# Two layers of gated cross-attention with top-two mixture-of-experts feed-forward

A Trainium2 kernel in Tile, and a series of changes to it. Each change is traced through the code, then its result is given.

For each of two layers the kernel runs cross-attention over four batches, routes every token to its two best experts, and adds the gated expert outputs back into `x_sb`. TensorE does the projections, scores, sums and transposes in PSUM banks, ScalarE the exponentials and affine steps, VectorE the reductions and routing arithmetic, and GpSimd many of the memsets, the iotas and the indirect DMAs. A `Routing` object per group of two batches scatters normalised rows into a DRAM buffer of `xgs`; a `Blocks` object loads 16 blocks of those rows, applies the experts, and scatters results into `yks` for `combine`. PE, ACT and DVE keep the written order of the code, and the tile framework derives semaphore waits from overlapping reads and writes of tiles and from the reuse of slots. Constants such as `eTs`, `m_pads` and `fill` own one slot each, while working tiles rotate through the slots of their tag.

## The inputs

The reference program's inputs, by name, type and shape:

~~~text
x: float32 [4, 512, 128]
ctx_1024: float32 [4, 77, 128]
itok_BxS_8_8191: int32 [4, 512]
itok_BxS2_1_8191: int32 [4, 77]
mask_BxSxS2_if1: int32 [4, 512, 77]
g_xattn: float32 [2]
g_ffn: float32 [2]
L0_xattn_Wq: float32 [128, 128]
L0_xattn_Wk: float32 [128, 128]
L0_xattn_Wv: float32 [128, 128]
L0_xattn_Wo: float32 [128, 128]
L0_xattn_bo: float32 [128]
L0_ffn_w_router: float32 [128, 8]
L0_ffn_w1: float32 [8, 128, 512]
L0_ffn_b1: float32 [8, 512]
L0_ffn_w2: float32 [8, 512, 128]
L0_ffn_b2: float32 [8, 128]
L1_xattn_W_q: float32 [128, 128]
L1_xattn_W_k: float32 [128, 128]
L1_xattn_W_v: float32 [128, 128]
L1_xattn_W_o: float32 [128, 128]
L1_ffn_gate_w: float32 [8, 128]
L1_ffn_w1: float32 [512, 8, 128]
L1_ffn_b1: float32 [8, 512]
L1_ffn_w2: float32 [128, 8, 512]
L1_ffn_b2: float32 [8, 128]
~~~

## The kernel

This version passes the check below.

~~~python
from contextlib import ExitStack
import concourse.bass as bass
import concourse.tile as tile
from concourse import mybir
from concourse._compat import with_exitstack
from concourse.masks import make_identity
F32 = mybir.dt.float32
I32 = mybir.dt.int32
BF16 = mybir.dt.bfloat16
AF = mybir.ActivationFunctionType
ALU = mybir.AluOpType
AX = mybir.AxisListType
P = 128
B, S, D = 4, 512, 128
KV = 77
H, HD = 16, 8
NT = S // P
E, F = 8, 512
NC = F // P
HB = 4
EPS = 1e-5
MASKED = -3e38
INV_SQRT_HD = 1.0 / (HD ** 0.5)
SLOPES = [(2.0 ** (-8.0 / H)) ** i for i in range(1, H + 1)]
CAP = B * S // 2
REGION = 2048
UNUSED = CAP
NFULL, NTAIL = 7, 9
MARKS = CAP // P
NBLK = NFULL + NTAIL
W2_AT, B1_AT, B2_AT = F, 2 * F, 2 * F + NC
WROW = 2 * F + NC + D
BIG = 1000.0
PAY = D + 2
SPARE = NFULL * 256 + NTAIL * P
@with_exitstack
def flamingo_kernel(ctx: ExitStack, tc: tile.TileContext, a: dict, out: bass.AP):
    nc = tc.nc
    PSUM = bass.MemoryType.PSUM
    ENG = mybir.EngineType
    const = ctx.enter_context(tc.tile_pool(name="const", bufs=1))
    wpool = ctx.enter_context(tc.tile_pool(name="weights", bufs=1))
    act = ctx.enter_context(tc.tile_pool(name="act", bufs=2))
    small = ctx.enter_context(tc.tile_pool(name="small", bufs=2))
    blk = ctx.enter_context(tc.tile_pool(name="blk", bufs=2))
    keep = ctx.enter_context(tc.tile_pool(name="keep", bufs=2))
    dram = ctx.enter_context(tc.tile_pool(name="dram", bufs=1, space=bass.MemoryType.DRAM))
    ps_mm = ctx.enter_context(tc.tile_pool(name="ps_mm", bufs=6, space=PSUM))
    ps_o = ctx.enter_context(tc.tile_pool(name="ps_o", bufs=1, space=PSUM))
    ctx.enter_context(tc.manual_schedule(engines={ENG.PE, ENG.Activation, ENG.DVE}))
    def bank():
        return ps_mm.tile([P, 512], F32, tag="mm", name="mm")
    def load(name, shape, src, dtype=F32, eng=None):
        t = wpool.tile(shape, dtype, tag=name, name=name)
        (eng or nc.sync).dma_start(out=t, in_=src)
        return t
    x_sb = [wpool.tile([P, NT, D], F32, tag=f"x{b}", name=f"x{b}") for b in range(B)]
    def load_x(b):
        nc.sync.dma_start(out=x_sb[b], in_=a["x"][b].rearrange("(t p) d -> p t d", p=P))
    load_x(0)
    ctxT = load("ctxT", [P, B * KV], a["ctxT"], eng=nc.scalar)
    W = [{}, {}]
    for l in range(2):
        W[l]["wk"] = load(f"wk{l}", [P, 2, D], a[f"wk{l}"], eng=nc.scalar)
        W[l]["wq"] = load(f"wq{l}", [P, 2, D], a[f"wq{l}"], eng=nc.scalar)
        if l == 0:
            wv = load("wv", [P, 2 * D], a["wv"], eng=nc.scalar)
            gates = wpool.tile([P, 4], F32, tag="gates", name="gates")
            nc.scalar.dma_start(out=gates[:, 0:2], in_=a["g_xattn"].partition_broadcast(P))
            nc.scalar.dma_start(out=gates[:, 2:4], in_=a["g_ffn"].partition_broadcast(P))
        W[l]["wo"] = load(f"wo{l}", [D, D], a[f"wo{l}"])
        W[l]["router"] = load(f"router{l}", [D, E], a[f"router{l}"])
        if l == 0:
            load_x(1)
            bo = wpool.tile([P, D], F32, tag="bo", name="bo")
            nc.sync.dma_start(out=bo, in_=a["bo"].partition_broadcast(P))
    load_x(2)
    load_x(3)
    qpos_i = load("qpos_i", [P, B * NT], a["qpos"], dtype=I32)
    kpos_i = wpool.tile([P, B * KV], I32, tag="kpos_i", name="kpos_i")
    nc.sync.dma_start(out=kpos_i, in_=a["kpos"].partition_broadcast(P))
    msk_i, mskT_i = [], []
    for b in range(B):
        msk_i.append(load(f"msk{b}", [P, NT, KV], a["mask"][b].rearrange("(t p) k -> p t k", p=P), dtype=I32))
        mskT_i.append(load(f"mskT{b}", [KV, S], a["maskT"][b], dtype=I32))
    ident = const.tile([P, P], F32, tag="ident", name="ident")
    make_identity(nc, ident)
    mhalf = const.tile([P, NT], F32, tag="mhalf", name="mhalf")
    nc.gpsimd.memset(mhalf, -0.5)
    def counted(name, shape, pattern, base=0, channel_multiplier=0, dtype=F32):
        t = const.tile(shape, dtype, tag=name, name=name)
        nc.gpsimd.iota(
            t, pattern=pattern, base=base, channel_multiplier=channel_multiplier,
            allow_small_or_imprecise_dtypes=True,
        )
        return t
    prow = counted("prow", [P, 1], [[0, 1]], channel_multiplier=1, dtype=I32)
    slot_i = const.tile([P, 2], I32, tag="slot_i", name="slot_i")
    nc.vector.tensor_scalar(slot_i[:, 0:1], prow, 15, None, ALU.bitwise_and)
    nc.vector.tensor_scalar(slot_i[:, 1:2], prow, 4, 1, ALU.arith_shift_right, ALU.bitwise_and)
    slot = const.tile([P, 2], F32, tag="slot", name="slot")
    nc.vector.tensor_copy(slot, slot_i)
    row_r = const.tile([P, 1], F32, tag="row_r", name="row_r")
    row_p = const.tile([P, 1], F32, tag="row_p", name="row_p")
    nc.vector.tensor_scalar(row_r, slot[:, 0:1], float(HD), None, ALU.is_equal)
    nc.vector.tensor_scalar(row_p, slot[:, 0:1], float(HD + 1), None, ALU.is_equal)
    base_slope = const.tile([P, 1], F32, tag="base_slope", name="base_slope")
    for g in range(HB):
        nc.vector.memset(base_slope[32 * g : 32 * g + 32, :], SLOPES[4 * g])
    k_scale, k_ones, k_slope = [], [], []
    for w in range(2):
        own = const.tile([P, 1], F32, tag=f"own{w}", name=f"own{w}")
        nc.vector.tensor_scalar(own, slot[:, 1:2], float(w), None, ALU.is_equal)
        t = const.tile([P, 1], F32, tag=f"k_scale{w}", name=f"k_scale{w}")
        nc.vector.tensor_scalar(t, own, INV_SQRT_HD, None, ALU.mult)
        k_scale.append(t)
        t = const.tile([P, 1], F32, tag=f"k_ones{w}", name=f"k_ones{w}")
        nc.vector.tensor_tensor(t, own, row_r, ALU.mult)
        k_ones.append(t)
        t = const.tile([P, 2], F32, tag=f"k_slope{w}", name=f"k_slope{w}")
        nc.vector.tensor_tensor(own, own, row_p, ALU.mult)
        nc.vector.tensor_tensor(own, own, base_slope, ALU.mult)
        for h in range(2):
            nc.vector.tensor_scalar(t[:, h : h + 1], own, SLOPES[2 * h + w] / SLOPES[0], None, ALU.mult)
        k_slope.append(t)
    ones_pat = const.tile([KV + 1, HB, 32], F32, tag="ones_pat", name="ones_pat")
    nc.vector.memset(ones_pat, 0.0)
    for j in range(HB):
        nc.vector.memset(ones_pat[:, j, j * HD : (j + 1) * HD], 1.0)
    eTs = []
    for i in range(8):
        t = const.tile([KV + 1, S], F32, tag=f"eT{i}", name=f"eT{i}")
        eTs.append(t)
    m_pads = []
    for i in range(2):
        t = const.tile([P, NT, 2, P], F32, tag=f"m_pad{i}", name=f"m_pad{i}")
        nc.vector.memset(t, 0.0)
        m_pads.append(t)
    kbs = []
    for l in range(2):
        kbs.append(const.tile([P, 2, 2, B, KV], F32, tag=f"kb{l}", name=f"kb{l}"))
    def keys(l):
        for h in range(2):
            ps = bank()
            nc.tensor.matmul(ps[:, : B * KV], lhsT=W[l]["wk"][:, h, :], rhs=ctxT, start=True, stop=True)
            for w in range(2):
                kb = kbs[l][:, h, w].rearrange("p b k -> p (b k)")
                nc.scalar.activation(
                    kb, ps[:, : B * KV], AF.Identity, bias=k_ones[w][:, 0:1], scale=k_scale[w][:, 0:1]
                )
                if l == 1:
                    nc.vector.scalar_tensor_tensor(kb, kpos, k_slope[w][:, h : h + 1], kb, ALU.mult, ALU.add)
    vbs = [const.tile([KV, 2, HB, HB, 32], F32, tag=f"vb{b}", name=f"vb{b}") for b in range(B)]
    def values(b):
        vb = vbs[b]
        nc.gpsimd.memset(vb, 0.0)
        ps = bank()
        nc.tensor.matmul(ps[:KV, : 2 * D], lhsT=ctxT[:, b * KV : (b + 1) * KV], rhs=wv, start=True, stop=True)
        v = ps[:KV, : 2 * D].rearrange("k (lg j d) -> k lg j d", j=HB, d=HD)
        o = vb.rearrange("k l g j c -> k (l g) j c")
        for j in range(HB):
            nc.vector.tensor_copy(o[:, :, j, j * HD : (j + 1) * HD], v[:, :, j, :])
    class Norm:
        def __init__(self, b):
            self.x = x_sb[b]
        def stats(self):
            x = self.x
            mv = small.tile([P, NT, 2], F32, tag="mv", name="mv", bufs=3)
            for t in range(NT):
                st = small.tile([P, 6], F32, tag="st", name="st", bufs=3)
                nc.vector.bn_stats(st, x[:, t, :])
                nc.vector.bn_aggr(mv[:, t, :], st)
            self.rstd = small.tile([P, NT], F32, tag="rstd", name="rstd", bufs=3)
            nc.gpsimd.tensor_scalar(self.rstd, mv[:, :, 1], EPS, None, ALU.add)
            nc.gpsimd.tensor_tensor(self.rstd, self.rstd, mhalf, ALU.pow)
            self.mv = mv
        def shift(self):
            self.nmr = small.tile([P, NT], F32, tag="nmr", name="nmr", bufs=3)
            nc.vector.scalar_tensor_tensor(self.nmr, self.mv[:, :, 0], -1.0, self.rstd, ALU.mult, ALU.mult)
        def norm(self, xn):
            self.xn = xn
            for t in range(NT):
                nc.scalar.activation(
                    xn[:, t, :D], self.x[:, t, :], AF.Identity, bias=self.nmr[:, t : t + 1],
                    scale=self.rstd[:, t : t + 1],
                )
        def turned(self):
            self.ps = bank()
            for t in range(NT):
                nc.tensor.transpose(self.ps[:, t * P : (t + 1) * P], self.xn[:, t, :D], ident)
            self.xnT = act.tile([P, S], F32, tag="xnT", name="xnT", bufs=3)
            nc.scalar.copy(self.xnT, self.ps)
    class Attention:
        def __init__(self, l, b):
            self.l, self.b = l, b
            self.qa, self.eT, self.ps = {}, {}, None
        def stats(self):
            self.norm = Norm(self.b)
            self.norm.stats()
            if self.l == 1:
                b = self.b
                self.sq = small.tile([P, NT, 2, 8], F32, tag="sq", name="sq")
                nc.gpsimd.tensor_tensor(
                    self.sq.rearrange("p t a x -> p t (a x)"),
                    qpos[:, b * NT : (b + 1) * NT].unsqueeze(2).to_broadcast([P, NT, H]),
                    slopes.unsqueeze(1).to_broadcast([P, NT, H]),
                    ALU.mult,
                )
        def turn(self):
            self.norm.shift()
            self.norm.norm(act.tile([P, NT, D], F32, tag="xn", name="xn"))
            if self.l == 0:
                x = x_sb[self.b]
                nc.gpsimd.tensor_tensor(x, x, gbo.unsqueeze(1).to_broadcast([P, NT, D]), ALU.add)
        def turned(self):
            self.norm.turned()
        def query(self):
            self.q = []
            for h in range(2):
                ps = bank()
                nc.tensor.matmul(ps, lhsT=W[self.l]["wq"][:, h, :], rhs=self.norm.xnT, start=True, stop=True)
                q = act.tile([P, S], F32, tag=f"q{h}", name=f"q{h}")
                nc.scalar.activation(q, ps, AF.Identity, bias=row_p[:, 0:1])
                self.q.append(q)
            self.mx = small.tile([P, NT, 2, 8], F32, tag="mx", name="mx")
        def scores(self, t):
            l, b = self.l, self.b
            ps = [bank() for _ in range(HB)]
            view = [p[:, : 4 * KV].rearrange("p (a w k) -> p a w k", a=2, w=2) for p in ps]
            if l == 1:
                for g in range(HB):
                    nc.tensor.matmul(
                        ps[g][:, : 4 * KV],
                        lhsT=ident16,
                        rhs=msk[b][:, t, :].unsqueeze(1).to_broadcast([P, 4, KV]),
                        start=True,
                        stop=False,
                    )
            for h in range(2):
                for g in range(HB):
                    rows = slice(32 * g, 32 * g + 32)
                    nc.tensor.matmul(
                        view[g][:, h],
                        lhsT=self.q[h][rows, t * P : (t + 1) * P],
                        rhs=kbs[l][rows, h, :, b, :],
                        start=(l == 0),
                        stop=(l == 0 or h == 1),
                    )
            for g in range(HB):
                nc.vector.tensor_reduce(self.mx[:, t, :, 2 * g : 2 * g + 2], view[g], AX.X, ALU.max)
        def lower(self):
            pad = m_pads[(self.l * B + self.b) % 2]
            self.pad = pad
            to = pad.rearrange("p t a (x i) -> p (t a) x i", i=16)[:, :, :, HD]
            mx = self.mx.rearrange("p t a x -> p (t a) x")
            if self.l == 0:
                nc.vector.tensor_scalar(to, mx, -1.0, None, ALU.mult)
            else:
                sq = self.sq.rearrange("p t a x -> p (t a) x")
                nc.vector.tensor_tensor(mx, mx, sq, ALU.subtract)
                nc.vector.scalar_tensor_tensor(to, mx, -1.0, sq, ALU.mult, ALU.subtract)
        def lowered(self):
            for h in range(2):
                ps = bank()
                for t in range(NT):
                    nc.tensor.transpose(ps[:, t * P : (t + 1) * P], self.pad[:, t, h, :], ident)
                qa = act.tile([P, S], F32, tag=f"qa{h}", name=f"qa{h}")
                nc.vector.tensor_tensor(qa, ps, self.q[h], ALU.add)
                self.qa[h] = qa
        def exps(self, j):
            l, b, h, w = self.l, self.b, j // 2, j % 2
            ps = [bank() for _ in range(HB)]
            if l == 1:
                for g in range(HB):
                    nc.tensor.matmul(ps[g][:KV, :], lhsT=ident16[:KV, :KV], rhs=mskT[b], start=True, stop=False)
            for g in range(HB):
                rows = slice(32 * g, 32 * g + 32)
                nc.tensor.matmul(
                    ps[g][:KV, :], lhsT=kbs[l][rows, h, w, b, :], rhs=self.qa[h][rows, :],
                    start=(l == 0), stop=True,
                )
            self.eT[j] = [eTs[4 * (j % 2) + g] for g in range(HB)]
            for g in range(HB):
                nc.scalar.activation(self.eT[j][g][:KV, :], ps[g][:KV, :], AF.Exp)
        def sums(self, j):
            if j == 0:
                self.o = ps_o.tile([P, S], F32, tag="o", name="o")
            for g in range(HB):
                nc.tensor.matmul(
                    self.o[g * 32 : (g + 1) * 32, :], lhsT=vbs[self.b][:, self.l, g, j, :],
                    rhs=self.eT[j][g][:KV, :], start=(j == 0), stop=(j == HB - 1),
                )
        def dens(self, j):
            n = KV + self.l
            if j == 0:
                self.den = ps_o.tile([P, S], F32, tag="den", name="den")
            for g in range(HB):
                nc.tensor.matmul(
                    self.den[g * 32 : (g + 1) * 32, :], lhsT=ones_pat[:n, j, :],
                    rhs=self.eT[j][g][:n, :], start=(j == 0), stop=(j == HB - 1),
                )
        def den_out(self):
            self.den_sb = act.tile([P, S], F32, tag="den_sb", name="den_sb", bufs=1)
            nc.scalar.copy(self.den_sb, self.den)
            self.oT = act.tile([P, S], F32, tag="oT", name="oT", bufs=1)
            nc.scalar.copy(self.oT, self.o)
        def invert(self):
            ps = bank()
            for t in range(NT):
                ts = slice(t * P, (t + 1) * P)
                nc.tensor.transpose(ps[:, ts], self.den_sb[:, ts], ident)
            rden = small.tile([P, NT, H], F32, tag="rden", name="rden")
            nc.vector.reciprocal(rden, ps.rearrange("p (t h d) -> p t h d", t=NT, d=HD)[:, :, :, 0])
            self.rden = act.tile([P, NT * H, HD], F32, tag="rdens", name="rdens", bufs=1)
            nc.scalar.copy(self.rden, rden.rearrange("p t h -> p (t h)").unsqueeze(2).to_broadcast([P, NT * H, HD]))
        def ratio(self):
            ps = bank()
            for t in range(NT):
                ts = slice(t * P, (t + 1) * P)
                nc.tensor.transpose(ps[:, ts], self.rden[:, t * H : (t + 1) * H, :].rearrange("p h d -> p (h d)"), ident)
            nc.vector.tensor_tensor(self.oT, self.oT, ps, ALU.mult)
        def finish(self):
            x = x_sb[self.b]
            ps = bank()
            for t in range(NT):
                ts = slice(t * P, (t + 1) * P)
                nc.tensor.matmul(ps[:, ts], lhsT=self.oT[:, ts], rhs=W[self.l]["wo"], start=True, stop=True)
            xf = x.rearrange("p t d -> p (t d)")
            nc.vector.scalar_tensor_tensor(xf, ps, gates[:, self.l : self.l + 1], xf, ALU.mult, ALU.add)
    class Routing:
        def __init__(self, l, group):
            self.l, self.group = l, group
            self.carry = None
            self.scatters = []
        def stats(self, b):
            self.b = b
            self.norm = Norm(b)
            self.norm.stats()
        def turn(self):
            self.norm.shift()
            self.rows = act.tile([P, 2, NT, PAY], F32, tag="rows", name="rows", bufs=3)
            self.norm.norm(self.rows[:, 0])
            nc.gpsimd.tensor_copy(self.rows[:, 1, :, :D], self.rows[:, 0, :, :D])
            nc.gpsimd.tensor_copy(self.rows[:, :, :, D + 1], pair_at[:, self.b % 2])
        def turned(self):
            self.norm.turned()
        def logits(self):
            ps = bank()
            lg = ps[:, : NT * E].rearrange("p (t e) -> p t e", e=E)
            for t in range(NT):
                nc.tensor.matmul(
                    lg[:, t, :], lhsT=self.norm.xnT[:, t * P : (t + 1) * P], rhs=W[self.l]["router"],
                    start=True, stop=True,
                )
            self.d = self.sm("d")
            r1 = self.sm("r1", (P, NT))
            nc.vector.tensor_reduce(r1, lg, AX.X, ALU.max)
            nc.vector.tensor_tensor(self.d, lg, self.wide(r1), ALU.subtract)
            self.p = self.sm("p")
            nc.scalar.activation(self.p, self.d, AF.Exp)
        def sm(self, name, shape=(P, NT, E)):
            return small.tile(list(shape), F32, tag=name, name=name, bufs=2)
        def wide(self, v):
            return v.unsqueeze(2).to_broadcast([P, NT, E])
        def first(self, q, n):
            s, c = self.sm(f"s{n}"), self.sm(f"c{n}", (P, NT))
            nc.vector.scalar_tensor_tensor(
                s, q, 0.0, rank.unsqueeze(1).to_broadcast([P, NT, E]), ALU.is_ge, ALU.mult
            )
            nc.vector.tensor_reduce(c, s, AX.X, ALU.max)
            nc.vector.tensor_tensor(self.pick[:, n], s, self.wide(c), ALU.is_equal)
        def choose(self):
            sm = self.sm
            self.pick = sm("pick", (P, 2, NT, E))
            self.first(self.d, 0)
            q, self.m1 = sm("q"), sm("m1", (P, NT))
            nc.vector.scalar_tensor_tensor(q, self.pick[:, 0], MASKED, self.d, ALU.mult, ALU.add)
            nc.vector.tensor_reduce(self.m1, q, AX.X, ALU.max)
            self.e1 = sm("e1", (P, NT))
            nc.scalar.activation(self.e1, self.m1, AF.Exp)
            self.q = q
        def choose_second(self):
            sm, q, self.chosen = self.sm, self.q, self.rows
            nc.vector.tensor_tensor(q, q, self.wide(self.m1), ALU.subtract)
            self.first(q, 1)
            r2 = sm("r2", (P, NT))
            nc.vector.tensor_reduce(r2, self.p, AX.X, ALU.add)
            nc.vector.reciprocal(r2, r2)
            gate = gates[:, 2 + self.l : 3 + self.l]
            nc.vector.tensor_scalar(self.rows[:, 0, :, D], r2, gate, None, ALU.mult)
            nc.vector.scalar_tensor_tensor(self.rows[:, 1, :, D], self.e1, gate, r2, ALU.mult, ALU.mult)
        def count(self):
            sm, pick = self.sm, self.pick
            m = sm("m")
            nc.vector.tensor_tensor(m, pick[:, 0], pick[:, 1], ALU.add)
            before = sm("before", (P, NT + 1, E))
            if self.carry is None:
                nc.vector.memset(before[:, 0, :], 0.0)
            else:
                nc.vector.tensor_copy(before[:, 0, :], self.carry)
            for t in range(NT):
                nc.vector.tensor_tensor(before[:, t + 1, :], before[:, t, :], m[:, t, :], ALU.add)
            self.carry = before[:, NT, :]
            self.ps = bank()
            place = self.ps[:, : NT * E]
            nc.tensor.matmul(place, lhsT=upper, rhs=m.rearrange("p t e -> p (t e)"), start=True, stop=False)
            nc.tensor.matmul(
                place, lhsT=ones, rhs=before[:, :NT, :].rearrange("p t e -> p (t e)"), start=False, stop=True
            )
        def send(self):
            pl = self.sm("pl")
            nc.vector.tensor_tensor(
                pl, self.ps[:, : NT * E].rearrange("p (t e) -> p t e", e=E),
                region.unsqueeze(1).to_broadcast([P, NT, E]), ALU.add,
            )
            v = self.sm("v", (P, 2, NT, E))
            nc.vector.tensor_tensor(v, self.pick, pl.unsqueeze(1).to_broadcast([P, 2, NT, E]), ALU.mult)
            to = small.tile([P, 2, NT], I32, tag="rows_to", name="rows_to", bufs=3)
            with nc.allow_low_precision(reason="one whole number and zeros"):
                nc.vector.tensor_reduce(to, v, AX.X, ALU.add)
            self.left = [(self.chosen, to, t, k) for t in range(NT) for k in range(2)]
        def scatter(self, n=2):
            for rows, to, t, k in self.left[:n]:
                i = nc.gpsimd.indirect_dma_start(
                    out=xgs[self.l][self.group][:, :],
                    out_offset=bass.IndirectOffsetOnAxis(ap=to[:, k, t : t + 1], axis=0),
                    in_=rows[:, k, t, :],
                    in_offset=None,
                )
                for other in self.scatters:
                    tc.declare_no_dep(i.ins, other.ins, reason="each pair has a row of its own")
                self.scatters.append(i)
            self.left = self.left[n:]
        def table(self):
            def sm(name, shape):
                return small.tile(list(shape), F32, tag=name, name=name, bufs=1)
            ps = bank()
            n = ps[:, :E]
            nc.tensor.matmul(n, lhsT=ones, rhs=self.carry, start=True, stop=True)
            over = sm("over", (P, E, MARKS))
            nc.vector.tensor_tensor(
                over, n.unsqueeze(2).to_broadcast([P, E, MARKS]), mark.unsqueeze(1).to_broadcast([P, E, MARKS]),
                ALU.is_gt,
            )
            o4 = over.rearrange("p e (i two) -> p e i two", two=2)
            ft = sm("ft", (P, 2, E))
            nc.vector.tensor_reduce(ft[:, 0, :], o4[:, :, :, 1], AX.X, ALU.add)
            nc.vector.tensor_reduce(ft[:, 1, :], o4[:, :, :, 0], AX.X, ALU.add)
            nc.vector.tensor_tensor(ft[:, 1, :], ft[:, 1, :], ft[:, 0, :], ALU.subtract)
            low = sm("low", (P, 2, E, E))
            for k in range(2):
                nc.vector.tensor_tensor(
                    low[:, k], ft[:, k, :].unsqueeze(1).to_broadcast([P, E, E]), below, ALU.mult
                )
            first = sm("first", (P, 2, E))
            nc.vector.tensor_reduce(first, low, AX.X, ALU.add)
            at = sm("at", (P, E, MARKS // 2))
            nc.vector.tensor_scalar(at, o4[:, :, :, 1], -BIG, BIG, ALU.mult, ALU.add)
            nc.vector.tensor_tensor(at, at, first[:, 0, :].unsqueeze(2).to_broadcast([P, E, MARKS // 2]), ALU.add)
            nc.vector.tensor_tensor(at, at, nth, ALU.add)
            hit = sm("hit", (P, (MARKS // 2 + 1) * E))
            nc.vector.scalar_tensor_tensor(
                hit[:, : MARKS // 2 * E], at.rearrange("p e i -> p (e i)"), full_no, full_row, ALU.is_equal, ALU.mult
            )
            tail = sm("tail", (P, E))
            nc.vector.tensor_scalar(tail, ft[:, 1, :], -BIG, BIG + NBLK - 1, ALU.mult, ALU.add)
            nc.vector.tensor_tensor(tail, tail, first[:, 1, :], ALU.subtract)
            row = sm("row", (P, E))
            nc.vector.scalar_tensor_tensor(row, ft[:, 0, :], 256.0, row_of[:, :, 0], ALU.mult, ALU.add)
            nc.vector.scalar_tensor_tensor(hit[:, MARKS // 2 * E :], tail, block_no, row, ALU.is_equal, ALU.mult)
            begin = sm("begin", (P, 1))
            nc.vector.tensor_reduce(begin, hit, AX.X, ALU.add)
            ps = bank()
            nc.tensor.transpose(ps[:1, :P], begin, ident)
            begins = small.tile([1, NBLK], I32, tag="begins", name="begins", bufs=1)
            nc.vector.tensor_scalar(begins, ps[:1, :NBLK], float(UNUSED), None, ALU.add)
            _, self.begins = nc.values_load_multi_w_load_instructions(
                begins, engines=(ENG.SP,), min_val=0, max_val=(E - 1) * REGION + CAP - P,
                skip_runtime_bounds_check_because="it is a block's first row, from a table of such rows",
            )
    class Blocks:
        def __init__(self, routing):
            self.r, self.l, self.group = routing, routing.l, routing.group
            self.w, self.x, self.xT, self.h = {}, {}, {}, {}
            self.scatters = []
        def size(self, i):
            return 2 if i < NFULL else 1
        def at(self, i):
            return 256 * i if i < NFULL else 256 * NFULL + P * (i - NFULL)
        def load_w(self, i):
            if i >= NBLK:
                return
            w = blk.tile([P, WROW], F32, tag="w", name="w", bufs=5)
            e = nc.s_assert_within(
                self.r.begins[i] >> 11, 0, E - 1,
                skip_runtime_bounds_check_because="a row lies in the region of an expert",
            )
            nc.sync.dma_start(out=w, in_=a[f"experts{self.l}"][bass.ds(e * P, P), :])
            self.w[i] = w
        def load_x(self, i):
            if i >= NBLK:
                return
            n = self.size(i)
            x = blk.tile([P, 2, PAY], F32, tag="xb", name="xb", bufs=6)
            nc.sync.dma_start(
                out=x[:, :n, :],
                in_=xgs[self.l][self.group][bass.ds(self.r.begins[i], n * P), :].rearrange("(s p) d -> p s d", p=P),
            )
            self.x[i] = x
        def turn(self, i):
            if i >= NBLK:
                return
            n, x = self.size(i), self.x[i]
            ps = bank()
            for s in range(n):
                nc.tensor.transpose(ps[:, s * P : (s + 1) * P], x[:, s, :D], ident)
            xT = blk.tile([P, 2 * P], F32, tag="xbT", name="xbT", bufs=2)
            nc.vector.tensor_copy(xT[:, : n * P], ps[:, : n * P])
            self.xT[i] = xT
        def up(self, i):
            if i >= NBLK:
                return
            n, w, xT = self.size(i) * P, self.w[i], self.xT.pop(i)
            h = blk.tile([P, NC, 2 * P], F32, tag="h", name="h", bufs=2)
            self.h[i] = h
            for half in range(2):
                ps = bank()
                for g in range(2):
                    c = 2 * half + g
                    nc.tensor.matmul(
                        ps[:, g * 256 : g * 256 + n], lhsT=w[:, c * P : (c + 1) * P], rhs=xT[:, :n],
                        start=True, stop=True,
                    )
                for g in range(2):
                    c = 2 * half + g
                    nc.scalar.activation(
                        h[:, c, :n], ps[:, g * 256 : g * 256 + n], AF.Gelu_apprx_tanh, bias=w[:, B1_AT + c : B1_AT + c + 1]
                    )
        def down(self, i):
            n, w, h, x = self.size(i), self.w.pop(i), self.h.pop(i), self.x.pop(i)
            y = bank()
            for s in range(n):
                for c in range(NC):
                    nc.tensor.matmul(
                        y[:, s * P : (s + 1) * P],
                        lhsT=h[:, c, s * P : (s + 1) * P],
                        rhs=w[:, W2_AT + c * P : W2_AT + (c + 1) * P],
                        start=(c == 0),
                        stop=(c == NC - 1),
                    )
            yb = blk.tile([P, 2, D], F32, tag="yb", name="yb", bufs=4)
            nc.vector.tensor_tensor(
                yb[:, :n, :],
                y[:, : n * P].rearrange("p (s d) -> p s d", s=n),
                w[:, B2_AT:].unsqueeze(1).to_broadcast([P, n, D]),
                ALU.add,
            )
            nc.vector.tensor_tensor(
                yb[:, :n, :], yb[:, :n, :], x[:, :n, D : D + 1].to_broadcast([P, n, D]), ALU.mult
            )
            to = blk.tile([P, 2], I32, tag="to", name="to", bufs=4)
            nc.vector.tensor_tensor(to[:, :n], x[:, :n, D + 1], spare[:, self.at(i) // P : self.at(i) // P + n], ALU.max)
            for s in range(n):
                k = nc.gpsimd.indirect_dma_start(
                    out=yks[self.l][self.group][:, :],
                    out_offset=bass.IndirectOffsetOnAxis(ap=to[:, s : s + 1], axis=0),
                    in_=yb[:, s, :],
                    in_offset=None,
                )
                for other in self.scatters:
                    tc.declare_no_dep(k.ins, other.ins, reason="each pair has a row of its own")
                self.scatters.append(k)
        def begin(self):
            for i in range(3):
                self.load_w(i)
            for i in range(4):
                self.load_x(i)
            self.turn(0)
            self.up(0)
            self.turn(1)
        def run(self, others):
            others = list(others)
            def other():
                if others:
                    others.pop(0)()
            for i in range(NBLK):
                self.load_w(i + 3)
                self.load_x(i + 4)
                self.up(i + 1)
                other()
                self.turn(i + 2)
                self.down(i)
                other()
            while others:
                other()
    def combine(l, b):
        x = x_sb[b]
        y = act.tile([P, 2, NT, D], F32, tag="y", name="y")
        for k in range(2):
            at = SPARE + k * CAP + b % 2 * S
            nc.sync.dma_start(out=y[:, k], in_=yks[l][b // 2][at : at + S, :].rearrange("(t p) d -> p t d", p=P))
        for k in range(2):
            (nc.gpsimd if l == 0 else nc.vector).tensor_tensor(x, x, y[:, k], ALU.add)
        if l == 1:
            nc.sync.dma_start(out=out[b].rearrange("(t p) d -> p t d", p=P), in_=x)
    at = [[Attention(l, b) for b in range(B)] for l in range(2)]
    at[0][0].stats()
    nc.scalar.activation(gates, gates, AF.Tanh)
    gbo = const.tile([P, D], F32, tag="gbo", name="gbo")
    nc.vector.tensor_scalar(gbo, bo, gates[:, 0:1], None, ALU.mult)
    keys(0)
    at[0][0].turn()
    at[0][0].turned()
    at[0][0].query()
    values(0)
    rank = const.tile([P, E], F32, tag="rank", name="rank")
    region = const.tile([P, E], F32, tag="region", name="region")
    below = const.tile([P, E, E], F32, tag="below", name="below")
    nc.gpsimd.memset(below, 0.0)
    for e in range(E):
        nc.gpsimd.memset(rank[:, e : e + 1], float(E - e))
        nc.gpsimd.memset(region[:, e : e + 1], float(REGION * e))
        if e:
            nc.gpsimd.memset(below[:, e, :e], 1.0)
    ones = const.tile([P, P], F32, tag="ones", name="ones")
    nc.gpsimd.memset(ones, 1.0)
    upper = const.tile([P, P], F32, tag="upper", name="upper")
    nc.gpsimd.affine_select(
        upper, ones, pattern=[[1, P]], compare_op=ALU.is_gt, fill=0.0, base=0, channel_multiplier=-1
    )
    mark = counted("mark", [P, MARKS], [[P, MARKS]])
    nth = counted("nth", [P, E, MARKS // 2], [[0, E], [1, MARKS // 2]])
    block_no = counted("block_no", [P, 1], [[0, 1]], channel_multiplier=1)
    row_of = counted("row_of", [P, E, MARKS // 2], [[REGION, E], [256, MARKS // 2]], base=-UNUSED)
    pair_at = counted(
        "pair_at", [P, 2, 2, NT], [[S, 2], [CAP, 2], [P, NT]], base=SPARE, channel_multiplier=1
    )
    spare = counted("spare", [P, SPARE // P], [[P, SPARE // P]], channel_multiplier=1)
    fill = const.tile([P, 2, CAP // P * PAY], F32, tag="fill", name="fill")
    nc.vector.memset(fill, 0.0)
    xgs, yks = [], []
    for l in range(2):
        xgs.append([dram.tile([E * REGION, PAY], F32, tag=f"xg{l}{g}", name=f"xg{l}{g}") for g in range(2)])
        yks.append([dram.tile([SPARE + 2 * CAP, D], F32, tag=f"yk{l}{g}", name=f"yk{l}{g}") for g in range(2)])
    def clear(l, g):
        xg = xgs[l][g]
        for e in range(0, E, 2):
            nc.sync.dma_start(
                out=xg[e * REGION : (e + 2) * REGION, :].rearrange("(r q) d -> r (q d)", r=2)[:, : CAP * PAY].rearrange(
                    "r (p f) -> p r f", p=P
                ),
                in_=fill,
            )
        nc.sync.dma_start(
            out=xg[UNUSED : UNUSED + 256, :].rearrange("(p r) d -> p (r d)", p=P),
            in_=fill.rearrange("p r f -> p (r f)")[:, : 2 * PAY],
        )
    clear(0, 0)
    clear(0, 1)
    def block_table():
        odd_i = const.tile([P, 1], I32, tag="odd_i", name="odd_i")
        nc.gpsimd.iota(odd_i, pattern=[[0, 1]], base=NFULL, channel_multiplier=1)
        nc.vector.tensor_scalar(odd_i, odd_i, 1, None, ALU.bitwise_and)
        second = const.tile([P, 1], F32, tag="second", name="second")
        nc.vector.tensor_copy(second, odd_i)
        half_no = const.tile([P, 1], F32, tag="half_no", name="half_no")
        nc.vector.tensor_tensor(half_no, block_no, second, ALU.add)
        nc.vector.tensor_scalar(half_no, half_no, -0.5, 0.5 * NFULL, ALU.mult, ALU.add)
        late = const.tile([P, 1], F32, tag="late", name="late")
        nc.vector.tensor_scalar(late, block_no, float(NFULL), None, ALU.is_ge)
        full_no = const.tile([P, 1], F32, tag="full_no", name="full_no")
        nc.vector.tensor_tensor(full_no, half_no, late, ALU.mult)
        nc.vector.tensor_tensor(full_no, full_no, block_no, ALU.add)
        nc.vector.tensor_tensor(second, second, late, ALU.mult)
        nc.vector.tensor_scalar(second, second, float(P), None, ALU.mult)
        full_row = const.tile([P, E * MARKS // 2], F32, tag="full_row", name="full_row")
        nc.vector.tensor_scalar(full_row, row_of.rearrange("p e i -> p (e i)"), second, None, ALU.add)
        return full_no, full_row
    def second_layer():
        qpos = const.tile([P, B * NT], F32, tag="qpos", name="qpos")
        nc.gpsimd.tensor_copy(qpos, qpos_i)
        kpos = const.tile([P, B * KV], F32, tag="kpos", name="kpos")
        nc.gpsimd.tensor_copy(kpos, kpos_i)
        slopes = const.tile([P, H], F32, tag="slopes", name="slopes")
        for g in range(HB):
            for h in range(2):
                for w in range(2):
                    i = 8 * h + 2 * g + w
                    nc.gpsimd.memset(slopes[:, i : i + 1], SLOPES[4 * g + 2 * h + w])
        ident16 = const.tile([P, P], BF16, tag="ident16", name="ident16")
        nc.gpsimd.tensor_copy(ident16, ident)
        for t in eTs:
            nc.gpsimd.memset(t[64 : KV + 1, :], 1.0)
        return qpos, kpos, slopes, ident16
    msk, mskT = [], []
    def mask(b):
        m = const.tile([P, NT, KV], BF16, tag=f"mb{b}", name=f"mb{b}")
        nc.gpsimd.tensor_scalar(m, msk_i[b], 0.0, MASKED, ALU.is_equal, ALU.mult)
        mT = const.tile([KV, S], BF16, tag=f"mbT{b}", name=f"mbT{b}")
        nc.gpsimd.tensor_scalar(mT, mskT_i[b], 0.0, MASKED, ALU.is_equal, ALU.mult)
        msk.append(m)
        mskT.append(mT)
    def first_scores(l):
        A = at[l]
        def stats(b):
            if l == 1:
                combine(0, b)
            A[b].stats()
        def pair(*f):
            return lambda: [g() for g in f]
        head = [lambda: stats(0), A[0].turn, A[0].turned, A[0].query] if l else []
        return head + [
            lambda: A[0].scores(0),
            lambda: (A[0].scores(1), stats(1)),
            lambda: (A[0].scores(2), A[1].turn()),
            lambda: (A[0].scores(3), A[1].turned()),
            lambda: (A[0].lower(), A[1].query()),
            A[0].lowered,
        ]
    for f in first_scores(0):
        f()
    for l in range(2):
        A = at[l]
        routings = [Routing(l, g) for g in range(2)]
        for b in range(B):
            more, rest, past = b + 1 < B, b + 2 < B, b > 0
            R = routings[(b - 1) // 2] if past else None
            late = routings[(b - 2) // 2] if b > 1 else None
            A[b].exps(0)
            if past:
                A[b - 1].invert()
            if more:
                A[b + 1].scores(0)
            if past:
                A[b - 1].ratio()
            if late:
                late.choose()
                if not more:
                    late.choose_second()
            A[b].exps(1)
            if past:
                A[b - 1].finish()
            A[b].sums(0)
            if more:
                A[b + 1].scores(1)
            A[b].dens(0)
            if past:
                R.stats(b - 1)
            if late:
                if more:
                    late.choose_second()
                else:
                    late.count()
                    late.send()
                    late.scatter(8)
            if l == 0:
                if more:
                    values(b + 1)
                mask(b)
            A[b].exps(2)
            if rest:
                if l == 1:
                    combine(0, b + 2)
                A[b + 2].stats()
            if past:
                R.turn()
            A[b].sums(1)
            if more:
                A[b + 1].scores(2)
            A[b].dens(1)
            if late:
                if more:
                    late.count()
                else:
                    late.table()
            A[b].exps(3)
            if past:
                R.turned()
            if rest:
                A[b + 2].turn()
            A[b].sums(2)
            if more:
                A[b + 1].scores(3)
            A[b].dens(2)
            if past:
                R.logits()
            if rest:
                A[b + 2].turned()
            if more:
                A[b + 1].lower()
            if late and more:
                late.send()
                late.scatter(4)
            A[b].sums(3)
            A[b].dens(3)
            A[b].den_out()
            if more:
                A[b + 1].lowered()
            if rest:
                A[b + 2].query()
            if late:
                late.scatter(4)
            if l == 0 and b == 0:
                full_no, full_row = block_table()
                qpos, kpos, slopes, ident16 = second_layer()
                clear(1, 0)
                clear(1, 1)
            if l == 0 and b == 1:
                keys(1)
        R = routings[1]
        blocks = [Blocks(r) for r in routings]
        blocks[0].begin()
        b = B - 1
        blocks[0].run([
            A[b].invert,
            A[b].ratio,
            A[b].finish,
            R.choose,
            R.choose_second,
            lambda: (R.stats(b), R.count()),
            R.send,
            R.turn,
            lambda: (R.turned(), R.scatter(4)),
            lambda: (R.logits(), R.scatter(4)),
            R.choose,
            R.choose_second,
            R.count,
            lambda: (R.table(), R.send(), R.scatter(8)),
        ])
        blocks[1].begin()
        blocks[1].run(first_scores(1) if l == 0 else [lambda: None] * 20 + [lambda: combine(1, 0), lambda: combine(1, 1)])
    for b in range(2, B):
        combine(1, b)
_OUT = ((B, S, D), "float32")
def _laid_out(i):
    import numpy as np
    def c(v):
        return np.ascontiguousarray(v)
    i = {k: np.asarray(v) for k, v in i.items()}
    a = {
        "x": c(i["x"]),
        "ctxT": c(i["ctx_1024"].reshape(B * KV, D).T),
        "qpos": c(i["itok_BxS_8_8191"].reshape(B * NT, P).T),
        "kpos": c(i["itok_BxS2_1_8191"].reshape(B * KV)),
        "mask": c(i["mask_BxSxS2_if1"]),
        "maskT": c(i["mask_BxSxS2_if1"].transpose(0, 2, 1)),
        "g_xattn": c(i["g_xattn"]),
        "g_ffn": c(i["g_ffn"]),
        "bo": c(i["L0_xattn_bo"]),
        "router0": c(i["L0_ffn_w_router"]),
        "router1": c(i["L1_ffn_gate_w"].T),
    }
    v = []
    for l, names in enumerate((("Wq", "Wk", "Wv", "Wo"), ("W_q", "W_k", "W_v", "W_o"))):
        q, k, w, o = (i[f"L{l}_xattn_{m}"].T for m in names)
        for n, m in (("wq", q), ("wk", k)):
            wide = np.zeros((D, 2, HB, 2, 16), np.float32)
            wide[..., :HD] = m.reshape(D, HB, 2, 2, HD).transpose(0, 2, 1, 3, 4)
            a[f"{n}{l}"] = wide.reshape(D, 2, D)
        a[f"wo{l}"] = c(o)
        v.append(w)
    a["wv"] = c(np.concatenate(v, 1))
    w1 = (i["L0_ffn_w1"], i["L1_ffn_w1"].transpose(1, 2, 0))
    w2 = (i["L0_ffn_w2"], i["L1_ffn_w2"].transpose(1, 2, 0))
    for l in range(2):
        rows = np.empty((E, P, WROW), np.float32)
        rows[:, :, :W2_AT] = w1[l]
        rows[:, :, W2_AT:B1_AT] = w2[l].reshape(E, NC, P, D).transpose(0, 2, 1, 3).reshape(E, P, NC * D)
        rows[:, :, B1_AT:B2_AT] = i[f"L{l}_ffn_b1"].reshape(E, NC, P).transpose(0, 2, 1)
        rows[:, :, B2_AT:] = i[f"L{l}_ffn_b2"][:, None, :]
        a[f"experts{l}"] = rows.reshape(E * P, WROW)
    return a
def kernel(**inputs):
    import concourse.bacc as bacc
    from concourse.bass_utils import run_bass_kernel_spmd
    nc = bacc.Bacc("TRN2", target_bir_lowering=False, num_devices=1)
    arrays, args = {}, {}
    for name, v in _laid_out(inputs).items():
        arrays[f"in_{name}"] = v
        args[name] = nc.dram_tensor(f"in_{name}", v.shape, mybir.dt.from_np(v.dtype), kind="ExternalInput").ap()
    out = nc.dram_tensor("out_0", _OUT[0], F32, kind="ExternalOutput").ap()
    with tile.TileContext(nc) as tc:
        flamingo_kernel(tc, args, out)
    r = run_bass_kernel_spmd(nc, [arrays], core_ids=[0])
    return r.results[0]["out_0"]
~~~

## The check

Each version is built for the chip and then run in the instruction-level simulator with its race detector on. The run must end, and the outputs must be finite and agree with the reference within bounds. A version can fail by a data race (a PSUM bank conflict among them), a semaphore race, a deadlock, NaN or inf, wrong values, a read of memory that it has not written, or a refusal by the build. The simulator fills memory that was never written with NaN and refuses most reads of bytes that still belong to an earlier tile. Tile gives a tile its slot at its first write; tiles of one tag take their slots in the order in which the code first writes them, while other ready work may be reordered; a deadlock over slots is found when the kernel is built.

## Change 1, to the kernel above

~~~diff
--- before.py
+++ after.py
@@ -130,11 +130,12 @@
     eTs = []
     for i in range(8):
         t = const.tile([KV + 1, S], F32, tag=f"eT{i}", name=f"eT{i}")
+        nc.gpsimd.memset(t[64 : KV + 1, :], 1.0)
         eTs.append(t)
     m_pads = []
     for i in range(2):
         t = const.tile([P, NT, 2, P], F32, tag=f"m_pad{i}", name=f"m_pad{i}")
-        nc.vector.memset(t, 0.0)
+        nc.gpsimd.memset(t, 0.0)
         m_pads.append(t)
     kbs = []
     for l in range(2):
@@ -637,7 +638,7 @@
     )
     spare = counted("spare", [P, SPARE // P], [[P, SPARE // P]], channel_multiplier=1)
     fill = const.tile([P, 2, CAP // P * PAY], F32, tag="fill", name="fill")
-    nc.vector.memset(fill, 0.0)
+    nc.gpsimd.memset(fill, 0.0)
     xgs, yks = [], []
     for l in range(2):
         xgs.append([dram.tile([E * REGION, PAY], F32, tag=f"xg{l}{g}", name=f"xg{l}{g}") for g in range(2)])
@@ -689,8 +690,6 @@
                     nc.gpsimd.memset(slopes[:, i : i + 1], SLOPES[4 * g + 2 * h + w])
         ident16 = const.tile([P, P], BF16, tag="ident16", name="ident16")
         nc.gpsimd.tensor_copy(ident16, ident)
-        for t in eTs:
-            nc.gpsimd.memset(t[64 : KV + 1, :], 1.0)
         return qpos, kpos, slopes, ident16
     msk, mskT = [], []
     def mask(b):
~~~

The change writes the ones into rows 64 to KV of each `eTs` tile when the tile is made instead of in `second_layer`, and moves the `m_pads` and `fill` memsets from `nc.vector` to `nc.gpsimd`. Two things are to be checked: whether row KV of every `eTs` tile holds 1.0 at each layer-1 `dens`, and whether `fill` and `m_pads` are zeroed before `clear` and `lower` use them.

`nc.gpsimd.memset(t[64 : KV + 1, :], 1.0)` writes partitions 64 to 77 of all eight `eTs` tiles before any other line touches them. Each tile has its own tag in `const`, so nothing else takes its slot. The one other writer is `exps`, through `self.eT[j][g][:KV, :]`, rows 0 to 76. Rows 64 to 76 overlap, which orders memset, Exp and matmul in that sequence. Row 77 has no second writer. `n = KV + self.l` is 77 in layer 0 and 78 in layer 1, so every layer-1 `dens` reads 1.0 in row 77.

The `m_pads` memsets cover each whole `[P, NT, 2, P]` tile and precede `lower` in the code. `lower` writes column 8 of each 16, which overlaps the Pool write and waits for it; `lowered` finds zeros in the other columns. `fill` is zeroed in full before `clear(0, 0)`. Each sync DMA in `clear` reads `fill`, so it waits for the Pool memset. The move changes only which engine is awaited.

Verdict: it passes the check.

Result: the version passed the check.

## Change 2, on top of change 1

~~~diff
--- before.py
+++ after.py
@@ -135,7 +135,7 @@
     m_pads = []
     for i in range(2):
         t = const.tile([P, NT, 2, P], F32, tag=f"m_pad{i}", name=f"m_pad{i}")
-        nc.gpsimd.memset(t, 0.0)
+        nc.vector.memset(t, 0.0)
         m_pads.append(t)
     kbs = []
     for l in range(2):
@@ -363,33 +363,32 @@
             return small.tile(list(shape), F32, tag=name, name=name, bufs=2)
         def wide(self, v):
             return v.unsqueeze(2).to_broadcast([P, NT, E])
-        def first(self, q, n):
-            s, c = self.sm(f"s{n}"), self.sm(f"c{n}", (P, NT))
-            nc.vector.scalar_tensor_tensor(
-                s, q, 0.0, rank.unsqueeze(1).to_broadcast([P, NT, E]), ALU.is_ge, ALU.mult
-            )
-            nc.vector.tensor_reduce(c, s, AX.X, ALU.max)
-            nc.vector.tensor_tensor(self.pick[:, n], s, self.wide(c), ALU.is_equal)
         def choose(self):
-            sm = self.sm
-            self.pick = sm("pick", (P, 2, NT, E))
-            self.first(self.d, 0)
-            q, self.m1 = sm("q"), sm("m1", (P, NT))
-            nc.vector.scalar_tensor_tensor(q, self.pick[:, 0], MASKED, self.d, ALU.mult, ALU.add)
-            nc.vector.tensor_reduce(self.m1, q, AX.X, ALU.max)
-            self.e1 = sm("e1", (P, NT))
-            nc.scalar.activation(self.e1, self.m1, AF.Exp)
-            self.q = q
-        def choose_second(self):
-            sm, q, self.chosen = self.sm, self.q, self.rows
-            nc.vector.tensor_tensor(q, q, self.wide(self.m1), ALU.subtract)
-            self.first(q, 1)
+            sm, wide, p = self.sm, self.wide, self.p
+            rank_b = rank.unsqueeze(1).to_broadcast([P, NT, E])
             r2 = sm("r2", (P, NT))
-            nc.vector.tensor_reduce(r2, self.p, AX.X, ALU.add)
+            nc.vector.tensor_reduce(r2, p, AX.X, ALU.add)
             nc.vector.reciprocal(r2, r2)
-            gate = gates[:, 2 + self.l : 3 + self.l]
-            nc.vector.tensor_scalar(self.rows[:, 0, :, D], r2, gate, None, ALU.mult)
-            nc.vector.scalar_tensor_tensor(self.rows[:, 1, :, D], self.e1, gate, r2, ALU.mult, ALU.mult)
+            nc.vector.tensor_tensor(p, p, wide(r2), ALU.mult)
+            gw = sm("gw", (P, 2, NT))
+            pick = sm("pick", (P, 2, NT, E))
+            self.pick = pick
+            def first(q, n):
+                m = gw[:, n, :]
+                nc.vector.tensor_reduce(m, q, AX.X, ALU.max)
+                s = sm(f"s{n}")
+                nc.vector.tensor_tensor(s, q, wide(m), ALU.is_equal)
+                nc.vector.tensor_tensor(s, s, rank_b, ALU.mult)
+                c = sm(f"c{n}", (P, NT))
+                nc.vector.tensor_reduce(c, s, AX.X, ALU.max)
+                nc.vector.tensor_tensor(pick[:, n], s, wide(c), ALU.is_equal)
+            first(p, 0)
+            q = sm("q")
+            nc.vector.scalar_tensor_tensor(q, pick[:, 0], -2.0, p, ALU.mult, ALU.add)
+            first(q, 1)
+            nc.vector.tensor_scalar(
+                self.rows[:, :, :, D], gw, gates[:, 2 + self.l : 3 + self.l], None, ALU.mult
+            )
         def count(self):
             sm, pick = self.sm, self.pick
             m = sm("m")
@@ -416,10 +415,11 @@
             )
             v = self.sm("v", (P, 2, NT, E))
             nc.vector.tensor_tensor(v, self.pick, pl.unsqueeze(1).to_broadcast([P, 2, NT, E]), ALU.mult)
+            f = self.sm("f", (P, 2, NT))
+            nc.vector.tensor_reduce(f, v, AX.X, ALU.add)
             to = small.tile([P, 2, NT], I32, tag="rows_to", name="rows_to", bufs=3)
-            with nc.allow_low_precision(reason="one whole number and zeros"):
-                nc.vector.tensor_reduce(to, v, AX.X, ALU.add)
-            self.left = [(self.chosen, to, t, k) for t in range(NT) for k in range(2)]
+            nc.vector.tensor_copy(to, f)
+            self.left = [(self.rows, to, t, k) for t in range(NT) for k in range(2)]
         def scatter(self, n=2):
             for rows, to, t, k in self.left[:n]:
                 i = nc.gpsimd.indirect_dma_start(
@@ -601,7 +601,7 @@
             at = SPARE + k * CAP + b % 2 * S
             nc.sync.dma_start(out=y[:, k], in_=yks[l][b // 2][at : at + S, :].rearrange("(t p) d -> p t d", p=P))
         for k in range(2):
-            (nc.gpsimd if l == 0 else nc.vector).tensor_tensor(x, x, y[:, k], ALU.add)
+            nc.vector.tensor_tensor(x, x, y[:, k], ALU.add)
         if l == 1:
             nc.sync.dma_start(out=out[b].rearrange("(t p) d -> p t d", p=P), in_=x)
     at = [[Attention(l, b) for b in range(B)] for l in range(2)]
@@ -734,8 +734,6 @@
                 A[b - 1].ratio()
             if late:
                 late.choose()
-                if not more:
-                    late.choose_second()
             A[b].exps(1)
             if past:
                 A[b - 1].finish()
@@ -746,12 +744,9 @@
             if past:
                 R.stats(b - 1)
             if late:
-                if more:
-                    late.choose_second()
-                else:
-                    late.count()
-                    late.send()
-                    late.scatter(8)
+                late.count()
+                late.send()
+                late.scatter(2)
             if l == 0:
                 if more:
                     values(b + 1)
@@ -768,9 +763,8 @@
                 A[b + 1].scores(2)
             A[b].dens(1)
             if late:
-                if more:
-                    late.count()
-                else:
+                late.scatter(2)
+                if b == 3:
                     late.table()
             A[b].exps(3)
             if past:
@@ -787,9 +781,8 @@
                 A[b + 2].turned()
             if more:
                 A[b + 1].lower()
-            if late and more:
-                late.send()
-                late.scatter(4)
+            if late:
+                late.scatter(2)
             A[b].sums(3)
             A[b].dens(3)
             A[b].den_out()
@@ -798,7 +791,7 @@
             if rest:
                 A[b + 2].query()
             if late:
-                late.scatter(4)
+                late.scatter(2)
             if l == 0 and b == 0:
                 full_no, full_row = block_table()
                 qpos, kpos, slopes, ident16 = second_layer()
@@ -814,15 +807,13 @@
             A[b].invert,
             A[b].ratio,
             A[b].finish,
+            lambda: (R.choose(), R.count()),
+            lambda: R.stats(b),
+            lambda: (R.send(), R.scatter(8)),
+            R.turn,
+            R.turned,
+            R.logits,
             R.choose,
-            R.choose_second,
-            lambda: (R.stats(b), R.count()),
-            R.send,
-            R.turn,
-            lambda: (R.turned(), R.scatter(4)),
-            lambda: (R.logits(), R.scatter(4)),
-            R.choose,
-            R.choose_second,
             R.count,
             lambda: (R.table(), R.send(), R.scatter(8)),
         ])
~~~

The change rebuilds `choose` on normalised probabilities, drops `choose_second`, reorders the routing steps, and moves the `m_pads` memset and `combine`'s adds to `nc.vector`. Two things are to be checked: whether `self.rows` in `choose` and `send` belongs to the batch whose `pick` is in use, and whether `gw` and `pick` name the two largest probabilities with ties broken by `rank`.

Only `turn` sets `self.rows`, one new tile per batch. At b = 2 both `late` and `R` are `routings[0]`. `late.choose()` stands after `exps(0)`, `late.count()` and `late.send()` after `dens(0)`, and `R.turn()` only after `exps(2)`; the `R.stats(b - 1)` between them sets `self.b` and `self.norm` alone. So column D and `self.left` both belong to batch 0, and the four `scatter(2)` calls use the stored tuples, 8 in all. At b = 3 `R` is `routings[1]`, a separate object. In `blocks[0].run` batch 2's `R.send` precedes `R.turn`.

In `first`, `s` holds `rank` (8 down to 1) where `q` equals its maximum and 0 elsewhere, so `is_equal` with `c` leaves one expert, the lowest index of a tie. For the second call the picked entry has lost 2.0 and is negative while the others are at least 0, so `gw[:, 1, :]` is the second largest. `f` adds one whole number of at most 15359 to zeros, so the copy into I32 is exact. The moved memset and adds keep their overlaps, hence their order.

Verdict: it passes the check.

Result: the version passed the check.

## Change 3, on top of change 1

~~~diff
--- before.py
+++ after.py
@@ -381,7 +381,7 @@
             nc.scalar.activation(self.e1, self.m1, AF.Exp)
             self.q = q
         def choose_second(self):
-            sm, q, self.chosen = self.sm, self.q, self.rows
+            sm, q = self.sm, self.q
             nc.vector.tensor_tensor(q, q, self.wide(self.m1), ALU.subtract)
             self.first(q, 1)
             r2 = sm("r2", (P, NT))
@@ -419,7 +419,7 @@
             to = small.tile([P, 2, NT], I32, tag="rows_to", name="rows_to", bufs=3)
             with nc.allow_low_precision(reason="one whole number and zeros"):
                 nc.vector.tensor_reduce(to, v, AX.X, ALU.add)
-            self.left = [(self.chosen, to, t, k) for t in range(NT) for k in range(2)]
+            self.left = [(self.rows, to, t, k) for t in range(NT) for k in range(2)]
         def scatter(self, n=2):
             for rows, to, t, k in self.left[:n]:
                 i = nc.gpsimd.indirect_dma_start(
~~~

The change drops the `self.chosen` attribute, so that `send` puts `self.rows`, as it stands at that call, into `self.left`. Two things are to be checked: whether column D of the tile that `scatter` sends has been written by `choose_second`, and whether `self.rows` at each `send` is the tile of the batch whose `pick` and `to` are in use.

`turn` writes columns 0 to 127 and column D + 1 = 129 of a new `rows` tile; column D = 128 is written only by `choose_second`. At l = 0, b = 2, `late` and `R` are one object, since (2 - 2) // 2 and (2 - 1) // 2 are both 0. In that trip `late.choose_second()` writes column 128 of batch 0's tile. `R.turn()` follows `exps(2)` and rebinds `self.rows` to batch 1's tile. `late.send()` comes after that, so `self.left` names batch 1's tile, and `late.scatter(4)` reads `rows[:, k, t, :]`, all 130 columns. Batch 1's `choose_second` is not called until b = 3, and a DMA does not wait for writes that follow it in the code. Column 128 is read unwritten.

`pick` and `to` at this `send` describe batch 0, so the tile is also the wrong batch's, and a chip would route batch 1's rows to batch 0's places. The other sends of this layer agree: at b = 3 `R` is `routings[1]`, and in `blocks[0].run` each `R.send` precedes the next `R.turn`. The scatter at b = 2 is where the run stops.

Verdict: it reads memory that it has not written, or goes out of bounds.

Result: the version read memory that it had not written, or went out of bounds.

~~~text
RuntimeError: Attempt to read data for sbuf tensor rows_1162 (id: 184) accessed memory that's partially uninitialized
~~~

## Change 4, on top of change 1

~~~diff
--- before.py
+++ after.py
@@ -690,6 +690,8 @@
                     nc.gpsimd.memset(slopes[:, i : i + 1], SLOPES[4 * g + 2 * h + w])
         ident16 = const.tile([P, P], BF16, tag="ident16", name="ident16")
         nc.gpsimd.tensor_copy(ident16, ident)
+        for t in eTs:
+            nc.gpsimd.memset(t[64 : KV + 1, :], 1.0)
         return qpos, kpos, slopes, ident16
     msk, mskT = [], []
     def mask(b):
~~~

The change adds to `second_layer` a second memset of 1.0 over rows 64 to KV of every `eTs` tile, keeping the one made at creation. Two things are to be checked: whether the last `sums` and `dens` reads of batch 0 precede the added memset, and whether `exps` rewrites rows 64 to KV-1 after it, before the next `sums` and `dens` read them.

`exps(j)` uses `eTs[4 * (j % 2) + g]`, so tiles 0 to 3 serve j = 0 and 2 and tiles 4 to 7 serve j = 1 and 3. In batch 0 their last readers are `sums(2)` and `dens(2)`, and `sums(3)` and `dens(3)`. `second_layer()` is called at l = 0, b = 0 after `den_out`, `lowered` and `query`, none of which touches `eTs`. Each added memset writes rows that those PE matmuls read, so it waits for them as a write after a read. Batch 0's sums are complete before rows 64 to 76 turn into ones.

The next writers are batch 1's `exps(0)` on tiles 0 to 3 and `exps(1)` on tiles 4 to 7. Each Exp writes rows 0 to 76, overlaps the memset in 64 to 76, and waits for it; `sums(0)`, `dens(0)`, `sums(1)` and `dens(1)` then read exponentials only. Row 77 is given 1.0 a second time, the value it had from creation, and layer-1 `dens` reads that. The tiles already own their `const` slots, so the memset asks for none.

Verdict: it passes the check.

Result: the version passed the check.

## Change 5, to the kernel above

~~~diff
--- before.py
+++ after.py
@@ -130,6 +130,7 @@
     eTs = []
     for i in range(8):
         t = const.tile([KV + 1, S], F32, tag=f"eT{i}", name=f"eT{i}")
+        nc.gpsimd.memset(t[64 : KV + 1, :], 1.0)
         eTs.append(t)
     m_pads = []
     for i in range(2):
~~~

The change adds a memset of 1.0 over rows 64 to KV of each `eTs` tile where the tile is made, while `second_layer` keeps its own. Two things are to be checked: whether the first `exps` writes to rows 64 to KV-1 come after the added memset, and whether the memset in `second_layer` stays ordered between batch 0's reads and batch 1's `exps`.

The added memset is the first write of each `eTs` tile, so the tile takes its `const` slot there; eight tags with `bufs=1` mean that no tile waits for another. It writes rows 64 to 77 with 1.0. The first later writers are batch 0's `exps(0)` on tiles 0 to 3 and `exps(1)` on tiles 4 to 7, in the main loop, writing rows 0 to 76 on ACT. The 13 shared rows make each Exp wait for the Pool memset, and `sums` and `dens` wait for the Exp. Layer-0 `dens` reads n = 77 rows, all exponentials.

`second_layer()` runs once, at l = 0, b = 0, after `A[b].dens(3)` and `A[b].den_out()` in the code. Its memset overwrites rows that batch 0's matmuls read, so Pool waits for PE. Batch 1's `exps(0)` and `exps(1)` overwrite rows 64 to 76 and wait for Pool, before the `sums` and `dens` that use them. Row 77 holds 1.0 after either memset and no `exps` writes it, so the 78-row reads of layer 1 get ones.

Verdict: it passes the check.

Result: the version passed the check.

## Change 6, on top of change 1

~~~diff
--- before.py
+++ after.py
@@ -417,9 +417,8 @@
             v = self.sm("v", (P, 2, NT, E))
             nc.vector.tensor_tensor(v, self.pick, pl.unsqueeze(1).to_broadcast([P, 2, NT, E]), ALU.mult)
             to = small.tile([P, 2, NT], I32, tag="rows_to", name="rows_to", bufs=3)
-            with nc.allow_low_precision(reason="one whole number and zeros"):
-                nc.vector.tensor_reduce(to, v, AX.X, ALU.add)
-            self.left = [(self.chosen, to, t, k) for t in range(NT) for k in range(2)]
+            nc.vector.tensor_reduce(to, v, AX.X, ALU.add)
+            self.left = [(self.rows, to, t, k) for t in range(NT) for k in range(2)]
         def scatter(self, n=2):
             for rows, to, t, k in self.left[:n]:
                 i = nc.gpsimd.indirect_dma_start(
~~~

The change removes the `allow_low_precision` context around the reduction into `to` and makes `send` queue `self.rows` instead of `self.chosen`. Two things are to be checked: whether the build accepts an add `tensor_reduce` with the I32 output `to` outside that context, and whether `self.rows` at each `send` is the tile of the batch that `pick` and `to` describe.

`to` is an I32 tile and `v` is F32, and the reduction uses `ALU.add`, so this call accumulates into an output that is not float32. In the version it starts from the call stood inside `with nc.allow_low_precision(reason="one whole number and zeros"):`, the declaration by which the builder lets such an accumulation through. The other add reductions, into `r2`, `ft`, `first` and `begin`, all write F32 tiles and need none. The builder tests the type and not the values, so it does not matter that each sum is one whole number of at most 15359. The first `send` reached is `late.send()` at l = 0, b = 2, and the build stops at `nc.vector.tensor_reduce(to, v, AX.X, ALU.add)`.

The second place holds another fault. At b = 2 `late` and `R` are both `routings[0]`, and `R.turn()` has already rebound `self.rows` to batch 1's tile, while `pick` and `to` describe batch 0; its column D is not yet written by `choose_second`. That fault shows only when the scatter runs, and the kernel is refused while it is still being built.

Verdict: the build refuses it.

Result: the version was refused by the build.

~~~text
ValueError: Not accumulating in float32! This might be a precision bug. Fix or silence `with nc.allow_low_precision(reason=...):`
  line 881, in kernel: flamingo_kernel(tc, args, out)
  line 790, in flamingo_kernel: late.send()
  line 420, in send: nc.vector.tensor_reduce(to, v, AX.X, ALU.add)
~~~

## Change 7, to the kernel above

~~~diff
--- before.py
+++ after.py
@@ -689,8 +689,6 @@
                     nc.gpsimd.memset(slopes[:, i : i + 1], SLOPES[4 * g + 2 * h + w])
         ident16 = const.tile([P, P], BF16, tag="ident16", name="ident16")
         nc.gpsimd.tensor_copy(ident16, ident)
-        for t in eTs:
-            nc.gpsimd.memset(t[64 : KV + 1, :], 1.0)
         return qpos, kpos, slopes, ident16
     msk, mskT = [], []
     def mask(b):
@@ -735,8 +733,6 @@
                 A[b - 1].ratio()
             if late:
                 late.choose()
-                if not more:
-                    late.choose_second()
             A[b].exps(1)
             if past:
                 A[b - 1].finish()
~~~

The change deletes the `eTs` memset from `second_layer` and the `choose_second` call that the main loop makes for the last batch. Two things are to be checked: whether row KV of each `eTs` tile is written before a layer-1 `dens` reads it, and whether `pick[:, 1]`, column D of `rows` and `self.chosen` are set for the batch that `count` and `send` handle at b = 3.

Row KV = 77 of an `eTs` tile is outside `[:KV, :]`, the rows `exps` writes, and the deleted memset was its only writer. `dens` reads n = 78 rows in layer 1, so row 77 is read unwritten there. That is a fault, and it lies in layer 1.

At l = 0, b = 3, `more` is False and `late` is `routings[0]`. `late.choose()` makes a new `pick` tile and writes `pick[:, 0]` by `self.first(self.d, 0)`. `pick[:, 1]` is written only by `self.first(q, 1)` in `choose_second`, whose remaining call in the loop stands under `if more:`. The other branch goes straight to `late.count()`, which adds `pick[:, 0]` and `pick[:, 1]`. The tag has two slots, and whichever of them this tile takes, nothing has written its `pick[:, 1]`. `self.chosen` is also still batch 0's tile. This is met first: layer 1 needs `combine(0, 0)`, which needs the blocks, whose `table` needs the carry made in this same `count`. The run stops on reading `pick`.

Verdict: it reads memory that it has not written, or goes out of bounds.

Result: the version read memory that it had not written, or went out of bounds.

~~~text
RuntimeError: Attempt to read data for sbuf tensor pick_1334 (id: 200) accessed memory that's uninitialized
~~~

## Change 8, on top of change 1

~~~diff
--- before.py
+++ after.py
@@ -130,7 +130,6 @@
     eTs = []
     for i in range(8):
         t = const.tile([KV + 1, S], F32, tag=f"eT{i}", name=f"eT{i}")
-        nc.gpsimd.memset(t[64 : KV + 1, :], 1.0)
         eTs.append(t)
     m_pads = []
     for i in range(2):
~~~

The change deletes the memset that wrote 1.0 into rows 64 to KV of each `eTs` tile at its creation. Two things are to be checked: whether rows 0 to KV-1 of each `eTs` tile are written by `exps` before `sums` and `dens` read them, and whether row KV has been set to 1.0 before `dens` reads KV + 1 rows in layer 1.

`exps` writes `self.eT[j][g][:KV, :]`, rows 0 to 76, for j = 0 to 3, and each `sums(j)` and `dens(j)` follows its `exps(j)` in the code and waits for those Exp writes. `sums` reads `[:KV, :]`, 77 rows. In layer 0 `dens` has `n = KV + self.l` = 77 as well. Every row read by `sums`, and every row read by layer-0 `dens`, has been written, so the whole of layer 0 runs.

Row 77 is the 78th row of the `[KV + 1, S]` tile. The deleted line was the only one that reached it: the version it starts from has no `eTs` memset in `second_layer`, and `exps` stops at row 76. At l = 1, b = 0, `A[b].exps(0)` fills tiles 0 to 3, `sums(0)` reads 77 rows, and `dens(0)` has n = 78. Its first matmul, g = 0, takes `self.eT[0][0][:78, :]`, which is `eTs[0]` with 77 rows written and row 77 not. `ones_pat[:n, j, :]` weighs that row with 1.0, so the unwritten memory would enter every denominator.

Verdict: it reads memory that it has not written, or goes out of bounds.

Result: the version read memory that it had not written, or went out of bounds.

~~~text
RuntimeError: Attempt to read data for sbuf tensor eT0_187 (id: 49) accessed memory that's partially uninitialized
~~~
